# A change to a kernel

A Trainium2 kernel in raw Bass for eight cores. Each change is traced through the code before it is run; then its result is given, and at the end why.

## The inputs

From the reference program:

~~~python
kernel_name = 'mk_seq_preln_d1_jaxref_1024_325dd4'
def setup_inputs(seed: int = 0):
    np.random.seed(seed)
    _w = jnp.asarray
    def _L0_attn_setup():
        import jax, jax.numpy as jnp
        import numpy as np
        DIM = 1024
        HEADS = 16
        GROUPS = 4
        DIM_HEAD = 64
        INNER = HEADS * DIM_HEAD
        KV_DIM = 2 * DIM_HEAD * GROUPS
        B, N = (4, 2048)
        EPS = 1e-06
        def _layernorm(x, scale, bias, eps=EPS):
            mu = jnp.mean(x, axis=-1, keepdims=True)
            var = jnp.mean(jnp.square(x - mu), axis=-1, keepdims=True)
            return (x - mu) * jax.lax.rsqrt(var + eps) * scale + bias
        key = jax.random.key(seed)
        ks = jax.random.split(key, 10)
        lecun = lambda k, shape: jax.random.normal(k, shape, jnp.float32) * (1.0 / np.sqrt(shape[0]))
        return {'x': jax.random.normal(ks[0], (B, N, DIM), jnp.float32), 'ln_scale': jnp.ones((DIM,), jnp.float32), 'ln_bias': jnp.zeros((DIM,), jnp.float32), 'Wq': lecun(ks[1], (DIM, INNER)), 'Wkv': lecun(ks[2], (DIM, KV_DIM)), 'qn_scale': jnp.ones((DIM_HEAD,), jnp.float32), 'qn_bias': jnp.zeros((DIM_HEAD,), jnp.float32), 'kn_scale': jnp.ones((DIM_HEAD,), jnp.float32), 'kn_bias': jnp.zeros((DIM_HEAD,), jnp.float32), 'Wout': lecun(ks[3], (INNER, DIM))}
    _L0_attn_in = _L0_attn_setup()
    def _L0_ffn_setup():
        import jax, jax.numpy as jnp
        import numpy as np
        EMBED_DIM = 1024
        HIDDEN = 4 * EMBED_DIM
        BATCH, SEQ = (4, 4096)
        EPS = 1e-05
        def _quant_weight(w):
            s = jnp.clip(jnp.mean(jnp.abs(w)), EPS, None)
            wq = jnp.clip(jnp.round(w / s), -1.0, 1.0) * s
            return w + jax.lax.stop_gradient(wq - w)
        def _quant_act(x):
            scale = 127.0 / jnp.clip(jnp.max(jnp.abs(x), axis=-1, keepdims=True), EPS, None)
            xq = jnp.clip(jnp.round(x * scale), -128.0, 127.0) / scale
            return x + jax.lax.stop_gradient(xq - x)
        def _bitlinear(x, w):
            return jnp.einsum('bsi,oi->bso', _quant_act(x), _quant_weight(w))
        key = jax.random.key(seed)
        k1, k2, k3 = jax.random.split(key, 3)
        x = jax.random.normal(k1, (BATCH, SEQ, EMBED_DIM), dtype=jnp.float32)
        w1 = jax.random.normal(k2, (HIDDEN, EMBED_DIM), dtype=jnp.float32) * (1.0 / np.sqrt(EMBED_DIM))
        w2 = jax.random.normal(k3, (EMBED_DIM, HIDDEN), dtype=jnp.float32) * (1.0 / np.sqrt(HIDDEN))
        return {'x': x, 'w1': w1, 'w2': w2}
    _L0_ffn_in = _L0_ffn_setup()
    _d = {
        "L0_attn_x": _L0_attn_in["x"],
        "L0_attn_ln_scale": _L0_attn_in["ln_scale"],
        "L0_attn_ln_bias": _L0_attn_in["ln_bias"],
        "L0_attn_Wq": _L0_attn_in["Wq"],
        "L0_attn_Wkv": _L0_attn_in["Wkv"],
        "L0_attn_qn_scale": _L0_attn_in["qn_scale"],
        "L0_attn_qn_bias": _L0_attn_in["qn_bias"],
        "L0_attn_kn_scale": _L0_attn_in["kn_scale"],
        "L0_attn_kn_bias": _L0_attn_in["kn_bias"],
        "L0_attn_Wout": _L0_attn_in["Wout"],
        "L0_ffn_w1": _L0_ffn_in["w1"],
        "L0_ffn_w2": _L0_ffn_in["w2"],
    }
    _x0 = _d["L0_attn_x"]
    _d["L0_attn_x"] = jax.random.normal(jax.random.fold_in(jax.random.key(seed), 1), (16, 2048, 1024), dtype=_x0.dtype)
    del _x0
    return _d
~~~

## The kernel

This version passes the check below. Parts that the changes do not touch are left out, as marked.

~~~python
import numpy as np
import ml_dtypes
from contextlib import ExitStack
import concourse.bass as bass
import concourse.mybir as mybir
from concourse.bass_utils import run_bass_kernel_spmd
from concourse.alu_op_type import AluOpType as OP
F32 = mybir.dt.float32
BF16 = mybir.dt.bfloat16
F16 = mybir.dt.float16
F8 = mybir.dt.float8e4
AF = mybir.ActivationFunctionType
AX = mybir.AxisListType
NSEQ, N, D, NH, NG, DH, HID = 2, 2048, 1024, 16, 4, 64, 4096
NT = NSEQ * N // 128
NB = NSEQ * N // 512
RND = 1536.0
TABLES = "natural_log_exp_and_others"
SLOTS = {"SG": 6, "SH": 4, "LK": 8, "LX": 4, "LAO": 2, "OUT": 4, "SPL": 4}
DMA = ("CONST", "SG", "SH", "LK", "LX", "LAO", "AOS", "OUT", "SPL", "LXT", "WRO", "WRQ", "WQS", "WOS")
TILES = {1: (0, 2), 2: (2, 6), 3: (6, 10), 4: (10, 14), 5: (14, 18), 6: (18, 22), 7: (22, 26), 8: (26, 32)}
STAGE = {2: 3, 3: 7, 4: 11, 5: 15, 6: 19}
FIRST = 36
PE_JOBS = ("XT", "KV", "KT", "Q", "QT", "AT", "WO", "YT", "F1", "HT", "F2", "WS")
def by_act(m, r):
    return r % 2 == 1 and (m == 1 or r < 10)
def chunk(j):
    return 10 + j if j < 6 else j - 6
class Plan:
    def __init__(self):
        self.order = {e: [] for e in ("pe", "act", "dve", "pool", "sp")}
        self.count = {}
        self.value = {}
        self.bank = {}
        self.due = []
        self.now = 0
    def put(self, engine, kind, *ix):
        name = kind + (str(ix[-1] % SLOTS[kind]) if kind in SLOTS else "")
        self.count[name] = self.count.get(name, 0) + 1
        self.value[(kind, *ix)] = (name, self.count[name] * (16 if kind in DMA else 1))
        self.order[engine].append((kind, *ix))
        if kind in PE_JOBS:
            self.bank[(kind, *ix)] = len(self.bank)
    def at(self, delay, engine, kind, *ix):
        self.due.append((self.now + delay, engine, kind, *ix))
    def flush(self, until=None):
        left = []
        for k, (when, *job) in enumerate(self.due):
            if until is not None and tuple(until) in self.value:
                left = left + self.due[k:]
                break
            if when <= self.now or until is not None:
                self.put(*job)
            else:
                left.append((when, *job))
        self.due = left
    def need(self, *job):
        if job not in self.value:
            self.flush(until=job)
        assert job in self.value, job
def make_plan():
    pl = Plan()
    put, at = pl.put, pl.at
    def lk(b):
        for T in range(4 * b, 4 * b + 4):
            put("sp", "LK", T)
    def bn(b):
        for T in range(4 * b, 4 * b + 4):
            put("dve", "BN", T)
    def x_in(b):
        lk(b)
        bn(b)
    def tick():
        pl.now += 1
        pl.flush()
    def x_norm(b):
        put("act", "RX", b)
        if b < 4:
            put("dve", "NM", b)
        for T in range(4 * b, 4 * b + 4):
            put("act" if b < 4 else "dve", "XN", T)
    def xt(b, j):
        put("pe", "XT", b, j)
        put("act" if b < 4 else "dve", "XTE", b, j)
    def kv(T):
        put("pe", "KV", T)
        put("act", "KVE", T)
        put("pool", "KSQ", T)
        if T % 4:
            put("dve", "KRD", T - 1)
    def k_hat(b):
        if b > 0:
            put("sp", "SPL", b)
        put("dve", "KRD", 4 * b + 3)
        put("act", "RK", b)
        for T in range(4 * b, 4 * b + 4):
            put("pool", "KN", T)
    def kt(b):
        put("pe", "KT", b)
        put("dve", "KTE", b)
    def q(T, h):
        if T >= 2:
            pl.need("QN", T - 2)
        put("pe", "Q", T, h)
        put("dve", "QE", T, h)
        if h == 1:
            put("pool", "QSQ", T)
            at(2, "dve", "QRD", T)
            at(3, "act", "RQ", T)
            at(4, "dve", "QN", T)
    def qt(T):
        pl.need("QN", T)
        put("pe", "QT", T)
        put("dve", "QTE", T)
    def lao(T):
        put("sp", "LAO", T)
    def at_(T):
        put("pe", "AT", T)
        put("dve", "ATE", T)
    def wo(T, h):
        pl.need("LX", T)
        if T and h == 0:
            pl.need("YQ", T - 1)
        put("pe", "WO", T, h)
        put("dve", "WOE", T, h)
        if h == 1:
            put("dve", "BN3", T)
            at(2, "act", "R3", T)
            at(3, "dve", "YQ", T)
    def yt(T):
        pl.need("YQ", T)
        put("pe", "YT", T)
        put("dve", "YTE", T)
    def f1(T, n):
        if T and n == 0:
            pl.need("HQ", T - 1)
        put("pe", "F1", T, n)
        put("dve", "F1E", T, n)
        if n == 7:
            at(1, "act", "GEL", T)
            at(2, "dve", "HQ", T)
    def ht(T, j):
        pl.need("HQ", T)
        put("pe", "HT", T, j)
        put("dve", "HTE", T, j)
    def f2(T, h, k):
        if k == 0:
            put("pe", "F2", T, h)
        else:
            pl.order["pe"].append(("F2+", T, h, k))
        if k == 3:
            put("dve", "F2E", T, h)
            if h == 1:
                put("sp", "OUT", T)
                if T + 4 < NT:
                    at(1, "sp", "LX", T + 4)
    def F1(T):
        return [(2.0, f1, T, n) for n in range(8)]
    def F2(T):
        return [(2.0, f2, T, h, k) for h in (0, 1) for k in range(4)]
    def HT(T):
        return [(0.6, ht, T, j) for j in range(4)]
    def Q(T):
        return [(2.0, q, T, h) for h in (0, 1)]
    def WO(T):
        return [(2.0, wo, T, h) for h in (0, 1)]
    def sg_user(i):
        if i < 2:
            return ("dve", "WKC", i)
        if i < 6:
            return ("pool", "WQC", i - 2)
        if i < 10:
            return ("act", "WOC", i - 6)
        if i < 42:
            m, r = 1 - (i - 10) // 16, (i - 10) % 16
            return ("act", "WA", m, r) if by_act(m, r) else ("dve", "WD", m, r)
        return ("dve", "WT", 0, i - 42)
    def weights(i):
        if i < 58:
            job = sg_user(i)
            if job[1] == "WQC":
                put("dve", "WQM", job[2])
            put(*job)
            if job[1] == "WQC" and job[2] == 3:
                put("sp", "WQS", 0)
            if job[1] == "WOC" and job[2] == 3:
                put("sp", "WOS", 0)
            if i in (25, 41):
                put("pe", "WS", job[2])
                put("dve", "WSE", job[2])
        else:
            put("dve", "WT", 1, i - 58)
        if 6 <= i < 37 or 43 <= i < 53:
            put("sp", "SG", i + 5)
        if 55 <= i < 71:
            put("sp", "SH", i - 55)
    put("pool", "ONES", 0)
    x_in(0)
    put("sp", "CONST", 0)
    x_norm(0)
    put("dve", "BND", 0)
    put("act", "BNA", 0)
# ... lines 203 to 221 left out
    for T in range(4):
# ... lines 223 to 232 left out
    for j in range(4):
        xt(2, j)
    weights(3)
    x_norm(3)
    k_hat(1)
    weights(4)
    weights(5)
    kv(8)
    kv(9)
    kt(1)
    kv(10)
    kv(11)
    put("sp", "SG", 8)
    put("sp", "SG", 9)
    put("sp", "SG", 10)
    xt(3, 0)
    q(0, 0)
    xt(3, 1)
    q(0, 1)
    tick()
    xt(3, 2)
    q(1, 0)
    tick()
    xt(3, 3)
    k_hat(2)
    tick()
    q(1, 1)
    tick()
    kv(12)
    qt(0)
    kv(13)
    tick()
    kt(2)
    q(2, 0)
    kv(14)
    tick()
    q(2, 1)
    kv(15)
    tick()
    qt(1)
    k_hat(3)
    tick()
    q(3, 0)
    tick()
    q(3, 1)
    tick()
    qt(2)
    kt(3)
    lk(4)
    tick()
    tick()
    tick()
    qt(3)
    bn(4)
    stream = 6
    for p in range(NB + 1):
        jobs = []
        if p == 0:
            for b in range(4, 8):
                jobs += [(0.0, x_norm, b)]
                if b < 7:
                    jobs += [(0.0, x_in, b + 1)]
                jobs += [(0.6, xt, b, 0), (0.6, xt, b, 1)]
                if b > 4:
                    jobs += [(0.0, k_hat, b - 1)]
                jobs += [(0.6, xt, b, 2), (0.6, xt, b, 3)]
                if b > 4:
                    jobs += [(0.6, kt, b - 1)]
                jobs += [(2.0, kv, T) for T in range(4 * b, 4 * b + 4)]
            jobs += [(0.0, k_hat, 7)]
        A = 4 * (p + 1)
        if p < 2:
            jobs += [(0.0, put, "sp", "LXT", p + 1)]
            jobs += Q(A) + [(0.6, kt, 7)] * (p == 0) + Q(A + 1) + [(0.6, qt, A)] + Q(A + 2) + [(0.6, qt, A + 1)] + Q(A + 3)
            jobs += [(0.6, qt, A + 2), (0.6, qt, A + 3)]
            if p == 1:
                jobs += [(0.0, put, "sp", "WRO", 1), (0.0, lao, 0), (0.0, lao, 1)]
                jobs += [(0.0, put, "sp", "LX", t) for t in range(4)]
                jobs += [(0.0, None)]
        if p:
            for T in range(*TILES[p]):
                if T == 0:
                    jobs += [(0.6, at_, 0)] + WO(0)
                jobs += [(0.6, yt, T)]
                if T + 1 < NT:
                    jobs += [(0.6, at_, T + 1)] + WO(T + 1)
                stage = STAGE.get(p) == T
                if stage:
                    jobs += [(0.0, put, "sp", "WRQ", p), (0.0, put, "sp", "LXT", p + 1)]
                jobs += F1(T)
                if stage:
                    jobs += HT(T - 1) + Q(A) + Q(A + 1) + Q(A + 2) + [(0.6, qt, A)] + Q(A + 3)
                    jobs += [(0.0, put, "sp", "WRO", p), (0.6, qt, A + 1), (0.6, qt, A + 2)] + F2(T - 1)[:4] + [(0.6, qt, A + 3)]
                    jobs += [(0.0, lao, T + 2)] + F2(T - 1)[4:]
                else:
                    if T + 2 < NT:
                        jobs += [(0.0, lao, T + 2)]
                    if T:
                        jobs += HT(T - 1) + F2(T - 1)
            if p == NB:
                jobs += HT(NT - 1) + F2(NT - 1)
        total = sum(j[0] for j in jobs)
        pos, spent, granted = 0, 0.0, 0.0
        bonus = 5.0
        base = (total - (TILES[p][1] - TILES[p][0]) * bonus if 0 < p < NB else total) / 64
        hold = [k for k, j in enumerate(jobs) if j[1] is None]
        if hold:
            early = sum(j[0] for j in jobs[:hold[0]])
            base, then = early / (FIRST - 4), (total - early - bonus) / (64 - FIRST)
        for k in range(64):
            pl.now += 1
            gelu = any(d[2] == "GEL" and d[0] <= pl.now for d in pl.due)
            pl.flush()
            if hold and k == FIRST:
                jobs.pop(hold[0])
                base, granted = then, spent
            while stream < min(74, 6 + (68 * (64 * p + k)) // (64 + FIRST)):
                weights(stream)
                stream += 1
            granted += base + (bonus if gelu and 0 < p < NB else 0.0)
            mid = spent if 1 < p < NB and k == 0 else (spent + granted) / 2
            last = k == 63
            if p < NB:
                i = 128 * p + 2 * k
                for kt2 in (i, i + 1):
                    put("pe", "S", kt2)
                    put("act", "EXP", kt2)
            while pos < len(jobs) and jobs[pos][1] and spent + jobs[pos][0] / 2 < mid:
                cost, fn, *args = jobs[pos]
                fn(*args)
                spent += cost
                pos += 1
            if p < NB or (p == NB and k == 0):
                for kt2 in (128 * p + 2 * k - 2, 128 * p + 2 * k - 1):
                    if kt2 >= 0:
# ... lines 368 to 370 left out
                        if kt2 % 128 == 127:
                            put("sp", "AOS", kt2 // 128)
            while pos < len(jobs) and jobs[pos][1] and (last or spent + jobs[pos][0] / 2 < granted):
                cost, fn, *args = jobs[pos]
                fn(*args)
                spent += cost
                pos += 1
        assert pos == len(jobs)
# ... lines 379 to 382 left out
    def __init__(self, q, plan, sems):
        self.q, self.plan, self.sems, self.passed = q, plan, sems, {}
    def wait_ge(self, *job):
        name, value = self.plan.value[job]
        if self.passed.get(name, 0) < value:
            self.q.wait_ge(self.sems[name], value)
            self.passed[name] = value
def build_program(detect_races=True):
# ... lines 391 to 394 left out
    x_in = nc.dram_tensor("x", [NSEQ * N, D], F32, kind="ExternalInput").ap()
    wq_in = nc.dram_tensor("wq", [D, D], F32, kind="ExternalInput").ap()
    wkv_in = nc.dram_tensor("wkv", [D, 512], F32, kind="ExternalInput").ap()
    wout_in = nc.dram_tensor("wout", [D, D], F32, kind="ExternalInput").ap()
    w1t_in = nc.dram_tensor("w1t", [D, HID], F32, kind="ExternalInput").ap()
    w2t_in = nc.dram_tensor("w2t", [HID, D], F32, kind="ExternalInput").ap()
    ln2_in = nc.dram_tensor("ln2", [128, 16], F32, kind="ExternalInput").ap()
    qkn_in = nc.dram_tensor("qkn", [128, 4], F32, kind="ExternalInput").ap()
    qkr_in = nc.dram_tensor("qkr", [128, 256], F32, kind="ExternalInput").ap()
    idb_in = nc.dram_tensor("idb", [128, 128], BF16, kind="ExternalInput").ap()
    idh_in = nc.dram_tensor("idh", [128, 128], F16, kind="ExternalInput").ap()
    ones_in = nc.dram_tensor("ones", [128, 128], F32, kind="ExternalInput").ap()
    y_out = nc.dram_tensor("y", [NSEQ * N, D], F32, kind="ExternalOutput").ap()
    scr_x = nc.dram_tensor("scr_x", [NB, 128, 4096], BF16).ap()
    scr_ao = nc.dram_tensor("scr_ao", [NB, 128, 4096], BF16).ap()
    scr_wq = nc.dram_tensor("scr_wq", [128, 8192], BF16).ap()
    scr_wo = nc.dram_tensor("scr_wo", [128, 8192], BF16).ap()
    def sb(name, width, dt):
        return es.enter_context(nc.sbuf_tensor(name, [128, width], dt))[:]
    W1f = sb("W1", 8 * HID, F8)
    W1 = W1f.rearrange("p (c w) -> p c w", w=HID)
    WOB = W1f.bitcast(BF16)[:, 8192:16384]
    W2f = sb("W2", 32 * D, F8)
    W2 = W2f.rearrange("p (c w) -> p c w", w=D)
    WR = sb("WR", 8192, BF16)
    WRc = WR.rearrange("p (c w) -> p c w", w=D)
    K = sb("K", 2 * 2 * N, BF16).rearrange("p (s g n) -> p s g n", s=2, g=2)
    V = sb("V", 2 * 4 * 16 * 65, BF16).rearrange("p (s g k d) -> p s g k d", s=2, g=4, k=16)
    QB = [sb(f"QB{i}", 4096, BF16) for i in range(2)]
    QBc = [a.rearrange("p (c w) -> p c w", w=512) for a in QB]
    WKV = QBc[1]
    Pf = sb("P", 4 * 1024, BF16)
    P = Pf.rearrange("p (k w) -> p k w", w=1024)
    AOf = sb("AO", 4 * 1024, BF16)
    AO = AOf.rearrange("p (t w) -> p t w", w=1024)
    XS = sb("XS", 2 * 1024, F32).rearrange("p (k w) -> p k w", w=1024)
    XSb = XS.rearrange("p k w -> p (k w)").bitcast(BF16)
    AOL = XSb[:, 0:2048].rearrange("p (k w) -> p k w", w=1024)
    AOT = XSb[:, 2048:4096].rearrange("p (k c w) -> p k c w", k=2, c=8)
    XQ = sb("XQ", 1024, F32)
    X2 = sb("X2", 4 * 1024, F32).rearrange("p (k w) -> p k w", w=1024)
    XC = sb("XC", 1024, F32)
    YB = sb("YB", 1024, F32)
    YQ = YB.bitcast(F16)[:, 0:1024]
    YT = YB.bitcast(BF16)[:, 1024:2048].rearrange("p (c w) -> p c w", w=128)
    KR = YB.rearrange("p (k w) -> p k w", w=256)
    KS = XC.rearrange("p (k w) -> p k w", w=256)
    H = sb("H", HID, F32)
    HQ = sb("HQ", HID, F16)
    XN = HQ.bitcast(BF16).rearrange("p (t w) -> p t w", w=1024)
    HT = sb("HT", HID, BF16)
    HTc = HT.rearrange("p (c w) -> p c w", w=128)
    XT = [a.rearrange("p (c w) -> p c w", w=512) for a in (QB[0], HT, Pf, HT, XSb, HT, XSb, HT)]
    SG = [W2f.bitcast(F32)[:, 2048 * k:2048 * k + 2048] for k in range(4)] + \
        [H[:, 2048 * k:2048 * k + 2048] for k in range(2)]
    SH = [SG[4], SG[5], HQ.bitcast(F32), HT.bitcast(F32)]
    XK = [X2[:, k] for k in range(4)] + [W1f.bitcast(F32)[:, 1024 * k:1024 * k + 1024] for k in range(4)]
    QH = sb("QH", 2 * 1024, BF16).rearrange("p (k w) -> p k w", w=1024)
    KH = XC.bitcast(BF16)[:, 1024:2048].rearrange("p (t w) -> p t w", w=256)
# ... lines 454 to 460 left out
    def col(name, width):
        cols[name] = sb("s_" + name, width, F32)
        return cols[name]
# ... lines 464 to 469 left out
    mvx = col("mvx", 2 * NT)
    rx = col("rx", NT)
    nmx = col("nmx", 16)
# ... lines 473 to 487 left out
    PS = es.enter_context(nc.psum_tensor("PS", [128, 2 * 1024], F32))[:].rearrange("p (k w) -> p k w", w=1024)
    PV = es.enter_context(nc.psum_tensor("PV", [128, 1024], F32))[:]
    PA = es.enter_context(nc.psum_tensor("PA", [128, 1024], F32))[:]
    PVr = PV.rearrange("p (r w) -> p r w", w=512)
    def bank(dt, *job):
        k = pl.bank[job] % 2
        return PA[:, 512 * k:512 * k + 512] if dt == F32 else \
            PA.bitcast(dt)[:, 1024 * k:1024 * k + 1024]
    CONSUMER = {"XT": "XTE", "KV": "KVE", "KT": "KTE", "Q": "QE", "QT": "QTE", "AT": "ATE", "WO": "WOE",
                "YT": "YTE", "F1": "F1E", "HT": "HTE", "F2": "F2E", "WS": "WSE"}
    by_bank = {n: job for job, n in pl.bank.items()}
    sems = {name: es.enter_context(nc.semaphore("m_" + name)) for name in pl.count}
    vseq = es.enter_context(nc.semaphore("vseq"))
    aseq = es.enter_context(nc.semaphore("aseq"))
    blk = es.enter_context(nc.Block())
    def stages(T):
        return max([2] + [p + 1 for p in STAGE if STAGE[p] + 2 <= T])
    @blk.sync
    def _(q):
        sp = Queue(q, pl, sems)
        for kind, *ix in pl.order["sp"]:
# ... lines 509 to 512 left out
            elif kind == "SG":
# ... lines 514 to 521 left out
                elif 16 <= i < 42:
                    m, r = 1 - (i - 16) // 16, (i - 16) % 16
                    sp.wait_ge("WA" if by_act(m, r) else "WD", m, r)
                elif i >= 48:
                    sp.wait_ge("WT", 0, i - 48)
# ... lines 527 to 540 left out
            elif kind == "SH":
# ... lines 542 to 547 left out
                    sp.wait_ge("XT", 7, 3)
                else:
                    sp.wait_ge("SPL", 7)
                    sp.wait_ge("KV", 31)
                q.dma_start(out=SH[r % 4].rearrange("p (c w) -> p c w", w=1024),
                            in_=w2t_in[256 * r:256 * r + 256].rearrange("(c p) w -> p c w", p=128)
                            ).then_inc(sems[f"SH{r % 4}"], 16)
            elif kind == "LK":
                T, = ix
                if T >= 8:
                    sp.wait_ge("XN", T // 4 * 4 - 5)
                q.dma_start(out=XK[T % 8], in_=x_in[128 * T:128 * T + 128]).then_inc(sems[f"LK{T % 8}"], 16)
            elif kind == "LX":
                T, = ix
                if T >= 4:
                    sp.wait_ge("OUT", T - 4)
                else:
                    sp.wait_ge("XN", 31)
                q.dma_start(out=X2[:, T % 4], in_=x_in[128 * T:128 * T + 128]).then_inc(sems[f"LX{T % 4}"], 16)
            elif kind == "AOS":
                p, = ix
                sp.wait_ge("NRM", 8 * p + 7)
                q.dma_start(out=scr_ao[p], in_=AOf).then_inc(sems["AOS"], 16)
            elif kind == "LAO":
                T, = ix
# ... lines 573 to 576 left out
                q.dma_start(out=AOL[:, T % 2], in_=scr_ao[T // 4, :, 1024 * (T % 4):1024 * (T % 4) + 1024]
                            ).then_inc(sems[f"LAO{T % 2}"], 16)
            elif kind == "SPL":
                b, = ix
                sp.wait_ge("XTE", b, 3)
                q.dma_start(out=scr_x[b], in_=(None, HT, Pf, HT, XSb, HT, XSb, HT)[b]).then_inc(sems[f"SPL{b % 4}"], 16)
            elif kind == "LXT":
                b, = ix
                sp.wait_ge("SPL", b)
                if b == 1:
                    sp.wait_ge("KV", 31)
# ... lines 588 to 602 left out
            elif kind == "WRQ":
                p, = ix
                sp.wait_ge("WO", STAGE[p] + 1, 1)
                q.dma_start(out=WR, in_=scr_wq).then_inc(sems["WRQ"], 16)
            elif kind == "OUT":
                T, = ix
                sp.wait_ge("F2E", T, 1)
                q.dma_start(out=y_out[128 * T:128 * T + 128], in_=X2[:, T % 4]).then_inc(sems[f"OUT{T % 4}"], 16)
        for T in range(NT - 4, NT):
            sp.wait_ge("OUT", T)
    @blk.tensor
    def _(q):
        pe = Queue(q, pl, sems)
        def free(kind, *ix):
            n = pl.bank[(kind, *ix)]
            if n >= 2:
                was, *wix = by_bank[n - 2]
                pe.wait_ge(CONSUMER[was], *wix)
        q.wait_ge(sems["CONST"], 96)
        for kind, *ix in pl.order["pe"]:
# ... lines 623 to 653 left out
            elif kind == "XT":
                b, j = ix
                free("XT", b, j)
                pe.wait_ge("XN", 4 * b + 3)
                o = bank(BF16, "XT", b, j)
                for c in (0, 1):
# ... lines 660 to 663 left out
            elif kind == "KV":
                T, = ix
# ... lines 666 to 702 left out
            elif kind == "QT":
                T, = ix
# ... lines 705 to 711 left out
            elif kind == "AT":
                T, = ix
# ... lines 714 to 720 left out
            elif kind == "WO":
# ... lines 722 to 726 left out
                for c in range(8):
                    ins = q.matmul(out=o, lhsT=AOT[:, T % 2, c], rhs=WRc[:, c, 512 * h:512 * h + 512],
                                   start=(c == 0), stop=(c == 7))
                ins.then_inc(sems["WO"], 1)
            elif kind == "YT":
                T, = ix
# ... lines 733 to 739 left out
            elif kind == "F1":
# ... lines 741 to 748 left out
                ins.then_inc(sems["F1"], 1)
            elif kind == "HT":
                T, j = ix
                free("HT", T, j)
                pe.wait_ge("HQ", T)
                o = bank(F16, "HT", T, j)
                for c in range(8):
                    ins = q.transpose(out=o[:, 128 * c:128 * c + 128],
                                      in_=HQ[:, 1024 * j + 128 * c:1024 * j + 128 * c + 128], identity=idh)
                ins.then_inc(sems["HT"], 1)
            elif kind in ("F2", "F2+"):
                T, h, k = (*ix, 0) if kind == "F2" else ix
                if k == 0:
                    free("F2", T, h)
                    pe.wait_ge("HTE", T, 3)
                    pe.wait_ge("WT", 1, 15)
                o = bank(F32, "F2", T, h)
                for c in range(8 * k, 8 * k + 8):
                    ins = q.matmul(out=o, lhsT=HTc[:, c], rhs=W2[:, c, 512 * h:512 * h + 512],
                                   start=(c == 0), stop=(c == 31))
                if k == 3:
                    ins.then_inc(sems["F2"], 1)
            elif kind == "WS":
                m, = ix
                free("WS", m)
                pe.wait_ge("WA", m, 15 if m else 9)
                pe.wait_ge("WD", m, 14 if m else 15)
                o = bank(F32, "WS", m)
                q.matmul(out=o[:, 0:16], lhsT=ones, rhs=wsum[:, 16 * m:16 * m + 16],
                         start=True, stop=True).then_inc(sems["WS"], 1)
    @blk.scalar
    def _(q):
        act = Queue(q, pl, sems)
        seq = [0]
        def then(ins):
            ins.then_inc(aseq, 1)
            seq[0] += 1
            q.wait_ge(aseq, seq[0])
        q.preload_act_table_set(TABLES)
        act.wait_ge("ONES", 0)
        for kind, *ix in pl.order["act"]:
            if kind == "EXP":
# ... lines 791 to 794 left out
                act.wait_ge("BNE", 0)
                act.wait_ge("SPL", 2)
                act.wait_ge("KV", 11)
                q.activation(out=P[:, i % 4], in_=PS[:, i % 2], func=AF.Exp, bias=nbnd[:, 0:1],
                             scale=0.125).then_inc(sems["EXP"], 1)
            elif kind == "GEL":
                T, = ix
                q.preload_act_table_set("gelu_and_others")
                act.wait_ge("F1E", T, 7)
                q.activation(out=H, in_=H, func=AF.Gelu).then_inc(sems["GEL"], 1)
                q.preload_act_table_set(TABLES)
            elif kind == "BNA":
                act.wait_ge("BND", 0)
                q.preload_act_table_set("sqrt_and_others")
                q.activation(out=gsum[:, 6:8], in_=gsum[:, 1:3], func=AF.Sqrt).then_inc(sems["BNA"], 1)
                q.preload_act_table_set(TABLES)
            elif kind == "RX":
                b, = ix
                act.wait_ge("BN", 4 * b + 3)
                v = mvx[:, 8 * b:8 * b + 8].rearrange("p (t k) -> p t k", k=2)[:, :, 1]
                o = rx[:, 4 * b:4 * b + 4]
                then(q.activation(out=o, in_=v, func=AF.Ln, bias=cst[:, 0:1], scale=float(1.0 + 1e-6)))
                q.activation(out=o, in_=o, func=AF.Exp, scale=-0.5).then_inc(sems["RX"], 1)
            elif kind == "XN":
                T, = ix
                b, t = divmod(T, 4)
                act.wait_ge("NM", b)
                if b:
                    act.wait_ge("XT", b - 1, 3)
                q.activation(out=XN[:, t], in_=XK[T % 8], func=AF.Identity, bias=nmx[:, T:T + 1],
                             scale=rx[:, T:T + 1]).then_inc(sems["XN"], 1)
            elif kind == "XTE":
                b, j = ix
                act.wait_ge("XT", b, j)
                if j == 0 and b == 3:
                    act.wait_ge("SPL", 1)
                    act.wait_ge("KV", 7)
                o = bank(BF16, "XT", b, j)
                xn = XT[b]
                for k in (0, 1):
                    c = 2 * j + k
                    ins = q.activation(out=xn[:, c], in_=o[:, 512 * k:512 * k + 512], func=AF.Identity,
                                       bias=ln2[:, 8 + c:9 + c], scale=ln2[:, c:c + 1])
                ins.then_inc(sems["XTE"], 1)
            elif kind == "KVE":
                T, = ix
# ... lines 841 to 846 left out
                q.activation(out=V[:, s, :, kt, 0:64], in_=o[:, 256:512].rearrange("p (g d) -> p g d", d=64),
                             func=AF.Copy)
                q.activation(out=KR[:, T % 4], in_=o[:, 0:256], func=AF.Copy).then_inc(sems["KVE"], 1)
            elif kind == "RK":
                b, = ix
                act.wait_ge("KRD", 4 * b + 3)
                o = rk[:, 16 * (b % 2):16 * (b % 2) + 16]
                then(q.activation(out=o, in_=ssk[:, 16 * (b % 2):16 * (b % 2) + 16], func=AF.Ln,
                                  bias=cst[:, 1:2], scale=1.0 / 64))
                q.activation(out=o, in_=o, func=AF.Exp, scale=-0.5).then_inc(sems["RK"], 1)
            elif kind == "RQ":
                T, = ix
                act.wait_ge("QRD", T)
                o = rq[:, 16 * (T % 2):16 * (T % 2) + 16]
                then(q.activation(out=o, in_=ssq[:, 16 * (T % 2):16 * (T % 2) + 16], func=AF.Ln,
                                  bias=cst[:, 1:2], scale=1.0 / 64))
                q.activation(out=o, in_=o, func=AF.Exp, scale=-0.5).then_inc(sems["RQ"], 1)
            elif kind == "R3":
                T, = ix
                act.wait_ge("BN3", T)
                o = r3[:, T:T + 1]
                then(q.activation(out=o, in_=mv3[:, 2 * T + 1:2 * T + 2], func=AF.Ln, bias=cst[:, 2:3]))
                q.activation(out=o, in_=o, func=AF.Exp, scale=-0.5).then_inc(sems["R3"], 1)
            elif kind == "WOC":
                i, = ix
                act.wait_ge("SG", 6 + i)
                q.activation(out=WOB[:, 2048 * i:2048 * i + 2048], in_=SG[i],
                             func=AF.Copy).then_inc(sems["WOC"], 1)
            elif kind == "WA":
                m, r = ix
# ... lines 877 to 879 left out
                q.activation(out=w, in_=w, func=AF.Abs,
                             accum_out=wsum[:, 16 * m + r:16 * m + r + 1]).then_inc(sems["WA"], 1)
    @blk.gpsimd
    def _(q):
        pool = Queue(q, pl, sems)
        for kind, *ix in pl.order["pool"]:
# ... lines 886 to 897 left out
            elif kind == "KSQ":
                T, = ix
                pool.wait_ge("KVE", T)
                if T >= 2:
                    pool.wait_ge("KRD", T - 2)
                q.tensor_tensor(out=KS[:, T % 2], in0=KR[:, T % 4], in1=KR[:, T % 4],
                                op=OP.mult).then_inc(sems["KSQ"], 1)
            elif kind == "KN":
                T, = ix
# ... lines 907 to 916 left out
            elif kind == "QSQ":
                T, = ix
# ... lines 919 to 924 left out
    def _(q):
        dve = Queue(q, pl, sems)
        seq = [0]
        def then(ins):
            ins.then_inc(vseq, 1)
            seq[0] += 1
            q.wait_ge(vseq, seq[0])
        for kind, *ix in pl.order["dve"]:
# ... lines 933 to 967 left out
                                            op0=OP.mult, op1=OP.add))
                q.tensor_scalar(out=nbnd, in0=gsum[:, 0:1], scalar1=-0.125 * 1.02, scalar2=-0.5,
                                op0=OP.mult, op1=OP.add).then_inc(sems["BNE"], 1)
            elif kind == "BN":
                T, = ix
                dve.wait_ge("LK", T)
                if T >= 2:
                    dve.wait_ge("BN", T - 2)
                st = bst[:, T % 2]
                q.bn_stats(out=st[:, 0:6], in_=XK[T % 8][:, 0:512])
                then(q.bn_stats(out=st[:, 6:12], in_=XK[T % 8][:, 512:1024]))
                q.bn_aggr(out=mvx[:, 2 * T:2 * T + 2], in_=st).then_inc(sems["BN"], 1)
            elif kind == "NM":
                b, = ix
                dve.wait_ge("RX", b)
                m = mvx[:, 8 * b:8 * b + 8].rearrange("p (t k) -> p t k", k=2)[:, :, 0]
                q.scalar_tensor_tensor(out=nmx[:, 4 * b:4 * b + 4], in0=m, scalar=-1.0, in1=rx[:, 4 * b:4 * b + 4],
                                       op0=OP.mult, op1=OP.mult).then_inc(sems["NM"], 1)
            elif kind == "XN":
                T, = ix
                b, t = divmod(T, 4)
                dve.wait_ge("RX", b)
                dve.wait_ge("BN", T)
                if b:
                    dve.wait_ge("XT", b - 1, 3)
                q.tensor_scalar(out=XN[:, t], in0=XK[T % 8], scalar1=mvx[:, 2 * T:2 * T + 1],
                                scalar2=rx[:, T:T + 1], op0=OP.subtract, op1=OP.mult).then_inc(sems["XN"], 1)
            elif kind == "XTE":
                b, j = ix
                dve.wait_ge("XT", b, j)
                if j == 0 and b == 4:
                    dve.wait_ge("QN", 3)
                elif j == 0:
                    dve.wait_ge("SPL", b - 2)
                    dve.wait_ge("KV", 4 * b - 5)
                o = bank(BF16, "XT", b, j)
                xn = XT[b]
                for k in (0, 1):
                    c = 2 * j + k
                    ins = q.tensor_scalar(out=xn[:, c], in0=o[:, 512 * k:512 * k + 512], scalar1=ln2[:, c:c + 1],
                                          scalar2=ln2[:, 8 + c:9 + c], op0=OP.mult, op1=OP.add)
                ins.then_inc(sems["XTE"], 1)
            elif kind == "KRD":
                T, = ix
                dve.wait_ge("KSQ", T)
                k = T // 4 % 2 * 16 + T % 4 * 4
                q.tensor_reduce(out=ssk[:, k:k + 4], in_=KS[:, T % 2].rearrange("p (g d) -> p g d", d=64),
                                axis=AX.X, op=OP.add).then_inc(sems["KRD"], 1)
            elif kind == "KTE":
                b, = ix
# ... lines 1018 to 1023 left out
            elif kind == "QE":
# ... lines 1025 to 1028 left out
                if T >= 4:
                    dve.wait_ge("SPL", 6)
                    dve.wait_ge("KV", 27)
                if T >= 12:
                    dve.wait_ge("WO", STAGE[T // 4 - 1] + 1, 1)
                q.tensor_copy(out=XS[:, T % 2, 512 * h:512 * h + 512],
                              in_=bank(F32, "Q", T, h)).then_inc(sems["QE"], 1)
            elif kind == "QRD":
                T, = ix
# ... lines 1038 to 1041 left out
            elif kind == "QN":
                T, = ix
# ... lines 1044 to 1050 left out
            elif kind == "QTE":
                T, = ix
# ... lines 1053 to 1060 left out
            elif kind == "ATE":
                T, = ix
                dve.wait_ge("AT", T)
                dve.wait_ge("QN", 4 * stages(T) + 3)
                if T >= 2:
                    dve.wait_ge("WO", T - 2, 1)
                q.tensor_copy(out=AOT[:, T % 2], in_=bank(BF16, "AT", T).rearrange("p (c w) -> p c w", w=128)
                              ).then_inc(sems["ATE"], 1)
            elif kind == "WOE":
                T, h = ix
                dve.wait_ge("WO", T, h)
                dve.wait_ge("LX", T)
                q.tensor_tensor(out=X2[:, T % 4, 512 * h:512 * h + 512], in0=bank(F32, "WO", T, h),
                                in1=X2[:, T % 4, 512 * h:512 * h + 512], op=OP.add).then_inc(sems["WOE"], 1)
            elif kind == "BN3":
                T, = ix
# ... lines 1077 to 1086 left out
            elif kind == "YQ":
                T, = ix
# ... lines 1089 to 1103 left out
            elif kind == "YTE":
                T, = ix
# ... lines 1106 to 1119 left out
            elif kind == "HQ":
                T, = ix
                dve.wait_ge("GEL", T)
                dve.wait_ge("WSE", 1)
                if T >= 1:
                    dve.wait_ge("HQ", T - 1)
                    dve.wait_ge("HT", T - 1, 3)
                else:
                    dve.wait_ge("XT", 7, 3)
# ... lines 1129 to 1136 left out
            elif kind == "HTE":
                T, j = ix
                dve.wait_ge("HT", T, j)
                if T >= 1:
                    dve.wait_ge("F2", T - 1, 1)
                else:
                    dve.wait_ge("SPL", 7)
                q.tensor_scalar(out=HT[:, 1024 * j:1024 * j + 1024], in0=bank(F16, "HT", T, j), scalar1=-RND,
                                scalar2=None, op0=OP.add).then_inc(sems["HTE"], 1)
            elif kind == "F2E":
                T, h = ix
                dve.wait_ge("F2", T, h)
                dve.wait_ge("HQ", T)
                q.scalar_tensor_tensor(out=X2[:, T % 4, 512 * h:512 * h + 512], in0=bank(F32, "F2", T, h),
# ... lines 1151 to 1176 left out
            elif kind == "WSE":
# ... lines 1178 to 1185 left out
                q.tensor_scalar(out=r[:, 4:5], in0=r[:, 1:2], scalar1=-0.5, scalar2=None,
                                op0=OP.mult).then_inc(sems["WSE"], 1)
            elif kind == "WD":
                m, r = ix
                dve.wait_ge("SG", 26 - 16 * m + r)
                dve.wait_ge("ONES", 0)
                q.tensor_reduce(out=wsum[:, 16 * m + r:16 * m + r + 1], in_=SG[(26 - 16 * m + r) % 6], axis=AX.X,
                                op=OP.add, apply_absolute_value=True).then_inc(sems["WD"], 1)
            elif kind == "WT":
                m, r = ix
                dve.wait_ge("WSE", m)
                if m == 0:
                    if r >= 6:
                        dve.wait_ge("SG", 42 + r)
                    dve.wait_ge("WOS", 0)
                    dve.wait_ge("XN", 31)
                    src = SG[r % 6]
                    r = chunk(r)
                else:
                    dve.wait_ge("SH", r)
                    dve.wait_ge("WT", 0, 15)
                    src = SH[r % 4]
                dst = W1[:, r // 2, 2048 * (r % 2):2048 * (r % 2) + 2048] if m == 0 else \
                    W2f[:, 2048 * r:2048 * r + 2048]
                then(q.tensor_scalar(out=dst, in0=src, scalar1=wred[:, 16 * m + 4:16 * m + 5], scalar2=None,
# ... lines 1211 to 1213 left out
    es.close()
    return nc
def head_order():
    out = []
    for c in range(8):
        a = c if c < 4 else c + 4
        out += list(range(64 * a, 64 * a + 64)) + list(range(64 * a + 256, 64 * a + 320))
    return np.array(out)
def make_inmaps(L):
    x = np.ascontiguousarray(np.asarray(L["L0_attn_x"], dtype=np.float32))
# ... lines 1224 to 1226 left out
    shared = dict(
# ... lines 1228 to 1235 left out
        qkn=np.ascontiguousarray(np.stack([np.tile(a, 2) for a in norms], axis=1)),
        qkr=np.ascontiguousarray(np.tile(np.concatenate(norms)[None], (128, 1))),
# ... lines 1238 to 1247 left out
def kernel(**inputs):
    nc = build_program()
    maps = make_inmaps(inputs)
    res = run_bass_kernel_spmd(nc, maps, core_ids=list(range(8)))
    out = np.empty((16, N, D), dtype=np.float32)
    for core in range(8):
        out[2 * core:2 * core + 2] = res.results[core]["y"].reshape(NSEQ, N, D)
    return out
~~~

## The check

Each version is built for the chip and then run in the instruction-level simulator with its race detector on. The run must end, and the outputs must be finite and agree with the reference within bounds. A version can fail by a data race, a semaphore race, a deadlock, NaN or inf, wrong values, a read of memory that it has not written, or a refusal by the build. The simulator fills memory that was never written with NaN and refuses most reads of bytes that still belong to an earlier tile. The race detector takes semaphore waits and drains, with what follows from them, as order. Queue order serves between TensorE's matmuls and transposes, except in the row-tile case below; on another engine it does not order a compute instruction's write after an earlier compute instruction's read, whatever the distance. It also counts as data races, when nothing orders them, two engines on one PSUM bank and 32-partition quadrant, reads included; two matmuls from different row tiles of one tiling mode into one bank and quadrant; and two Pool instructions in which different Q7 cores both read or both write the same 16 partitions, the cores being counted from each operand's start partition. A wait on an engine's compute instruction covers its earlier compute instructions. Most reads of SBUF or PSUM bytes last written under another tensor's name are refused, padding included.

## Change 1, to the kernel above

~~~diff
--- before.py
+++ after.py
@@ -18,12 +18,12 @@
 TABLES = "natural_log_exp_and_others"
 SLOTS = {"SG": 6, "SH": 4, "LK": 8, "LX": 4, "LAO": 2, "OUT": 4, "SPL": 4}
 DMA = ("CONST", "SG", "SH", "LK", "LX", "LAO", "AOS", "OUT", "SPL", "LXT", "WRO", "WRQ", "WQS", "WOS")
-TILES = {1: (0, 2), 2: (2, 6), 3: (6, 10), 4: (10, 14), 5: (14, 18), 6: (18, 22), 7: (22, 26), 8: (26, 32)}
-STAGE = {2: 3, 3: 7, 4: 11, 5: 15, 6: 19}
-FIRST = 36
+TILES = {1: (0, 3), 2: (3, 7), 3: (7, 11), 4: (11, 15), 5: (15, 19), 6: (19, 23), 7: (23, 27), 8: (27, 32)}
+STAGE = {2: 4, 3: 8, 4: 12, 5: 16, 6: 20}
+FIRST = 24
 PE_JOBS = ("XT", "KV", "KT", "Q", "QT", "AT", "WO", "YT", "F1", "HT", "F2", "WS")
 def by_act(m, r):
-    return r % 2 == 1 and (m == 1 or r < 10)
+    return r % 4 != 3 if m else r % 2 == 1 and r < 10
 def chunk(j):
     return 10 + j if j < 6 else j - 6
 class Plan:
@@ -77,6 +77,8 @@
         put("act", "RX", b)
         if b < 4:
             put("dve", "NM", b)
+        xn(b)
+    def xn(b):
         for T in range(4 * b, 4 * b + 4):
             put("act" if b < 4 else "dve", "XN", T)
     def xt(b, j):
@@ -92,6 +94,10 @@
         if b > 0:
             put("sp", "SPL", b)
         put("dve", "KRD", 4 * b + 3)
+        k_hat2(b)
+    def gap(cost):
+        return (cost, list)
+    def k_hat2(b):
         put("act", "RK", b)
         for T in range(4 * b, 4 * b + 4):
             put("pool", "KN", T)
@@ -175,6 +181,8 @@
             m, r = 1 - (i - 10) // 16, (i - 10) % 16
             return ("act", "WA", m, r) if by_act(m, r) else ("dve", "WD", m, r)
         return ("dve", "WT", 0, i - 42)
+    def pace(step):
+        return 20 + step if step < 22 else 42 + (step - 22) // 2
     def weights(i):
         if i < 58:
             job = sg_user(i)
@@ -254,52 +262,71 @@
     q(1, 0)
     tick()
     xt(3, 3)
+    weights(6)
+    weights(7)
     k_hat(2)
     tick()
     q(1, 1)
     tick()
     kv(12)
     qt(0)
+    weights(8)
     kv(13)
     tick()
     kt(2)
     q(2, 0)
+    weights(9)
     kv(14)
     tick()
     q(2, 1)
     kv(15)
     tick()
+    weights(10)
+    weights(11)
     qt(1)
     k_hat(3)
     tick()
     q(3, 0)
+    weights(12)
+    weights(13)
     tick()
     q(3, 1)
+    weights(14)
     tick()
     qt(2)
     kt(3)
     lk(4)
+    weights(15)
+    weights(16)
     tick()
+    weights(17)
     tick()
+    weights(18)
     tick()
     qt(3)
     bn(4)
-    stream = 6
+    weights(19)
+    stream = 20
     for p in range(NB + 1):
         jobs = []
         if p == 0:
             for b in range(4, 8):
-                jobs += [(0.0, x_norm, b)]
+                jobs += [(0.0, put, "act", "RX", b)] + [gap(1.5)] + [(0.0, xn, b)]
+                if b > 4:
+                    jobs += [(0.0, put, "dve", "KRD", 4 * b - 1), (0.0, put, "sp", "SPL", b - 1)]
                 if b < 7:
-                    jobs += [(0.0, x_in, b + 1)]
-                jobs += [(0.6, xt, b, 0), (0.6, xt, b, 1)]
+                    jobs += [(0.0, lk, b + 1)]
+                jobs += [gap(2.0), (0.6, xt, b, 0), (0.6, xt, b, 1)]
                 if b > 4:
-                    jobs += [(0.0, k_hat, b - 1)]
+                    jobs += [(0.0, k_hat2, b - 1)]
                 jobs += [(0.6, xt, b, 2), (0.6, xt, b, 3)]
+                if b < 7:
+                    jobs += [(0.0, bn, b + 1)]
+                jobs += [(2.0, kv, 4 * b), (2.0, kv, 4 * b + 1)]
                 if b > 4:
                     jobs += [(0.6, kt, b - 1)]
-                jobs += [(2.0, kv, T) for T in range(4 * b, 4 * b + 4)]
-            jobs += [(0.0, k_hat, 7)]
+                jobs += [(2.0, kv, 4 * b + 2), (2.0, kv, 4 * b + 3)]
+            jobs += [gap(2.0), (0.0, put, "dve", "KRD", 31), (0.0, put, "sp", "SPL", 7), gap(2.0), (0.0, k_hat2, 7)]
         A = 4 * (p + 1)
         if p < 2:
             jobs += [(0.0, put, "sp", "LXT", p + 1)]
@@ -311,21 +338,27 @@
                 jobs += [(0.0, None)]
         if p:
             for T in range(*TILES[p]):
+                new = p > 1 and T == TILES[p][0]
                 if T == 0:
                     jobs += [(0.6, at_, 0)] + WO(0)
+                if new:
+                    jobs += [(0.0, lao, T + 1)]
                 jobs += [(0.6, yt, T)]
-                if T + 1 < NT:
-                    jobs += [(0.6, at_, T + 1)] + WO(T + 1)
+                out = [(0.6, at_, T + 1)] + WO(T + 1) if T + 1 < NT else []
+                if not new:
+                    jobs += out
                 stage = STAGE.get(p) == T
                 if stage:
                     jobs += [(0.0, put, "sp", "WRQ", p), (0.0, put, "sp", "LXT", p + 1)]
                 jobs += F1(T)
+                if new:
+                    jobs += out
                 if stage:
                     jobs += HT(T - 1) + Q(A) + Q(A + 1) + Q(A + 2) + [(0.6, qt, A)] + Q(A + 3)
                     jobs += [(0.0, put, "sp", "WRO", p), (0.6, qt, A + 1), (0.6, qt, A + 2)] + F2(T - 1)[:4] + [(0.6, qt, A + 3)]
                     jobs += [(0.0, lao, T + 2)] + F2(T - 1)[4:]
                 else:
-                    if T + 2 < NT:
+                    if T + 2 < NT and T + 2 < 4 * p:
                         jobs += [(0.0, lao, T + 2)]
                     if T:
                         jobs += HT(T - 1) + F2(T - 1)
@@ -346,11 +379,11 @@
             if hold and k == FIRST:
                 jobs.pop(hold[0])
                 base, granted = then, spent
-            while stream < min(74, 6 + (68 * (64 * p + k)) // (64 + FIRST)):
+            while stream < min(74, pace(64 * p + k)):
                 weights(stream)
                 stream += 1
             granted += base + (bonus if gelu and 0 < p < NB else 0.0)
-            mid = spent if 1 < p < NB and k == 0 else (spent + granted) / 2
+            mid = spent if 1 < p and k == 0 else (spent + granted) / 2
             last = k == 63
             if p < NB:
                 i = 128 * p + 2 * k
@@ -554,9 +587,11 @@
                             ).then_inc(sems[f"SH{r % 4}"], 16)
             elif kind == "LK":
                 T, = ix
-                if T >= 8:
+                if T >= 16:
+                    sp.wait_ge("XN", T // 4 * 4 - 1 if T >= 20 else 11)
+                elif T >= 8:
                     sp.wait_ge("XN", T // 4 * 4 - 5)
-                q.dma_start(out=XK[T % 8], in_=x_in[128 * T:128 * T + 128]).then_inc(sems[f"LK{T % 8}"], 16)
+                q.dma_start(out=XK[T % (8 if T < 16 else 4)], in_=x_in[128 * T:128 * T + 128]).then_inc(sems[f"LK{T % 8}"], 16)
             elif kind == "LX":
                 T, = ix
                 if T >= 4:
@@ -771,8 +806,8 @@
             elif kind == "WS":
                 m, = ix
                 free("WS", m)
-                pe.wait_ge("WA", m, 15 if m else 9)
-                pe.wait_ge("WD", m, 14 if m else 15)
+                pe.wait_ge("WA", m, 14 if m else 9)
+                pe.wait_ge("WD", m, 15)
                 o = bank(F32, "WS", m)
                 q.matmul(out=o[:, 0:16], lhsT=ones, rhs=wsum[:, 16 * m:16 * m + 16],
                          start=True, stop=True).then_inc(sems["WS"], 1)
@@ -821,7 +856,7 @@
                 act.wait_ge("NM", b)
                 if b:
                     act.wait_ge("XT", b - 1, 3)
-                q.activation(out=XN[:, t], in_=XK[T % 8], func=AF.Identity, bias=nmx[:, T:T + 1],
+                q.activation(out=XN[:, t], in_=XK[T % (8 if T < 16 else 4)], func=AF.Identity, bias=nmx[:, T:T + 1],
                              scale=rx[:, T:T + 1]).then_inc(sems["XN"], 1)
             elif kind == "XTE":
                 b, j = ix
@@ -974,8 +1009,8 @@
                 if T >= 2:
                     dve.wait_ge("BN", T - 2)
                 st = bst[:, T % 2]
-                q.bn_stats(out=st[:, 0:6], in_=XK[T % 8][:, 0:512])
-                then(q.bn_stats(out=st[:, 6:12], in_=XK[T % 8][:, 512:1024]))
+                q.bn_stats(out=st[:, 0:6], in_=XK[T % (8 if T < 16 else 4)][:, 0:512])
+                then(q.bn_stats(out=st[:, 6:12], in_=XK[T % (8 if T < 16 else 4)][:, 512:1024]))
                 q.bn_aggr(out=mvx[:, 2 * T:2 * T + 2], in_=st).then_inc(sems["BN"], 1)
             elif kind == "NM":
                 b, = ix
@@ -990,7 +1025,7 @@
                 dve.wait_ge("BN", T)
                 if b:
                     dve.wait_ge("XT", b - 1, 3)
-                q.tensor_scalar(out=XN[:, t], in0=XK[T % 8], scalar1=mvx[:, 2 * T:2 * T + 1],
+                q.tensor_scalar(out=XN[:, t], in0=XK[T % (8 if T < 16 else 4)], scalar1=mvx[:, 2 * T:2 * T + 1],
                                 scalar2=rx[:, T:T + 1], op0=OP.subtract, op1=OP.mult).then_inc(sems["XN"], 1)
             elif kind == "XTE":
                 b, j = ix
@@ -1198,7 +1233,7 @@
                     if r >= 6:
                         dve.wait_ge("SG", 42 + r)
                     dve.wait_ge("WOS", 0)
-                    dve.wait_ge("XN", 31)
+                    dve.wait_ge("XN", 15)
                     src = SG[r % 6]
                     r = chunk(r)
                 else:
~~~

### Trace

1. The hunks, in diff order.
   - `TILES`, `STAGE`, `FIRST` shift. `by_act` gives m=1 rows with r%4≠3 to Act.
   - `xn` and `k_hat2` are split out; `gap` and `pace` are new.
   - `weights(6)`..`weights(19)` move into the head.
   - The p=0 job list is reordered: RX/XN, KRD/SPL, LK/BN, KT.
   - At a `new` tile, WO(T+1) follows F1(T) and `lao` moves.
   - The stream rate becomes `pace`, and `mid` for p=8 changes.
   - LK, BN and both XN forms use X2 slots 0..3 from T=16.
   - WS waits change; WT m=0 waits XN 15 instead of XN 31.

2. Plan helpers. `gap` stores `(cost, list)`. `list` is truthy, so the scheduler calls `list()` and adds the cost; only `None` matches `hold`. `xn` is a closure that exists before `x_norm` is first called. Each wait is safe from deadlock if its target is put earlier in the global order, so the steps below check that.

3. XK slots. T=16..19 land in X2[0..3], last held by T=8..11. `sp.wait_ge("XN", ... else 11)` covers them: XN 11 follows NM 2, RX 2 and BN 11, so the BN reads are covered as well. T=20 waits XN 19, T=28 waits XN 27. In the jobs, `lk(b+1)` comes after `xn(b)`, so the target is already put. Semaphore names stay `LK{T%8}`: T=20 adds to LK4, whose earlier value was consumed by BN 12, itself ordered before XN 15. Every reader changed its index the same way (bn_stats twice, activation, tensor_scalar). LX 0..3 still waits XN 31 before refilling X2.

4. Can the XN counter be met by the wrong increments? Act makes 0..15 and Vector 16..31. XN 16 waits XT 3,3, whose matmul side waited XN 15. That chain orders the two engines.

5. WT m=0 with `dve.wait_ge("XN", 15)`. W1f holds XK[4..7] in bytes 0..16383, used last by T=12..15. XN 15 completes after BN 15 through RX, so both the Act and the Vector reads are ordered before the write. WOB occupies bytes 16384..32767 and is guarded by `WOS`. Nothing after T=15 uses W1f as XK.

6. WA/WD. For m=1 Act takes 12 rows, the last being r=14; Vector takes 3, 7, 11, 15. WS waits WA 14 and WD 15, which are the last of each. For m=0 the last ones are 9 and 15, as waited. Is a destroyed slot reused? WA takes Abs in place, while WT r<6 rereads SG 36..41, which are m=0 r=10..15: all `WD`, read-only. The SG refill wait calls `by_act` itself, so it follows the new split. Lines 877 to 879 are left out.

7. Stream. The head now puts `weights(6)`..`weights(19)`, and stream starts at 20, which leaves no hole or repeat. Each `weights(i)` with 6 ≤ i < 37 or 43 ≤ i < 53 puts SG i+5, which waits the user i−1, put earlier. For i≥42 the put is at step 2i−60: WT 0,0 at step 24, SH 0 at 50, SH 2 at 54, SH 3 at 56, the last WT 1,15 at 86.

8. Does SH 3 wait for an SPL 7 that sits later on the same SP queue? The p=0 cost is 13.9 + 3×14.5 + 4 (gaps) + 19 = 80.4, so `base` = 1.256. XT 7,3 needs granted > 48.5, which is k=38. KV 31 needs > 56.4, k=44. SPL 7 follows the first tail gap at spent 59.4, k=47. SH 2 at 54 and SH 3 at 56 come after these, so this suspected deadlock does not occur; the margin is nine steps.

9. H, HQ and HT as SH slots against the FFN. WT 1,15 is put at step 86, which is p=1 k=22. The `None` hold releases at k=24, so F1E, HQ and HTE come later on Vector. Only WT's first instruction runs through `then`; F1E waits `WT` 1,15, so WT's reads are ordered before the later writes.
   Early p=1 jobs cost 18.4 against a grant of 0.92 per step for 24 steps; they reach the hold in time.

10. KRD/KN/KT. KRD 4b−1 is put after `xn(b)` and before KV 4b, once per block (k_hat(3) gives 15, the tail gives 31). KSQ 4b+1 waits KRD 4b−1, already put. RK b−1 and KN follow before KVE 4b on Act. ssk slot reuse: KRD 4b follows KSQ 4b, KVE 4b on Act, and thereby RK b−2. KT b−1 now sits between KV 4b+1 and 4b+2, after its KN. The KN and KVE waits are left out, but the put order they would need is kept. SPL b−1 stays before XTE b+1 needs it. BN b+1 comes after lk b+1 and before RX b+1.

11. LAO by hand.
    - p=1: 0, 1, then 2 (T=0) and 3 (T=1); T=2 gives 4<4, none.
    - p=2: `new` T=3 gives 4, then 5; stage T=4 gives 6; T=5 gives 7; T=6 none.
    - p=3: 8, 9, 10, 11. p=7: 24..27. p=8: 28..31.
    
    Each appears once, in order. scr_ao block p−1 is stored by AOS at k=0, and `mid = spent` keeps jobs out before it, now for p=8 too, where `lao(28)` is first.

12. Stage tiles. TILES[2] starts at 3 and STAGE[2]=4, so the stage tile is never `new`; WO 5 precedes WRQ 2, which waits WO 5,1. AOL/AOT share XS with Q: LAO 5 is consumed by AT 5 before Q(12), and QE waits WO 5. LAO 6 comes after QT 15; `stages(6)` = 3, and ATE 6 waits QN 15. p=6 gives STAGE 20 and TILES start 19, with the same shape.

13. `new` order. T=3: YT 3 needs YQ 3, made by WO(3) at T=2 in p=1. F1(3) reads YT before YQ 4 exists. WO(4) needs LX 4, put after F2(0) at T=1. X2 slots 3 and 0 differ. p=8 ends with HT(31) and F2(31).

14. Weighing. No wait was found whose target comes later, and no buffer reuse was left unguarded. The riskiest access is WT m=0 writing W1f while blocks 4..7 still load x, closed by `XK[T % (8 if T < 16 else 4)]` with `wait_ge("XN", 15)`; next is SH 3 behind SPL 7, closed by the counts of step 8. Residual risk lies in the omitted waits. A pass is the forecast.

Verdict before the run: it passes the check (chance of passing: 85 in 100).

### Result

The version deadlocked.

~~~text
DeadlockException: Deadlock detected!
simulate(): machine quiescent with 5 timeline(s) still parked — deadlock:
  Core 0: DVE waits for PE, PE waits for DVE.
  Core 0: DVE is stuck at I-27476 (EventSemaphore, just before kernel.py:1165): m_HT (Sem186) is 105 and must be >= 108. PE I-19218 (Matmult, kernel.py:791) would add 1, but comes 8 instructions after I-19210, where PE is stuck; 22 more instructions would add to it.
  Core 0: PE is stuck at I-19210 (EventSemaphore, just before kernel.py:791): m_WOE (Sem176) is 57 and must be >= 58. DVE I-27488 (TensorTensor, kernel.py:1108) would add 1, but comes 12 instructions after I-27476, where DVE is stuck; 6 more instructions would add to it.
  Core 0: PL is stuck at I-27793 (EventSemaphore, just after kernel.py:957): barrier_Pool_Activation_PE_DVE_SP_gather (Sem96) is 0 and must be >= 4. ACT I-27784 (Drain, just after kernel.py:840) would add 1, but comes 33 instructions after I-23959, where ACT is stuck; 3 more instructions would add to it.
  Core 0: ACT is stuck at I-23959 (EventSemaphore, just before kernel.py:903): m_BN3 (Sem177) is 28 and must be >= 29. DVE I-27497 (TensorReduce, kernel.py:1120) would add 1, but comes 21 instructions after I-27476, where DVE is stuck; 3 more instructions would add to it.
  Core 0: SP is stuck at I-472 (EventSemaphore, just before kernel.py:645): m_F2E (Sem189) is 52 and must be >= 54. DVE I-27513 (TensorScalarPtr, kernel.py:1185) would add 1, but comes 37 instructions after I-27476, where DVE is stuck; 11 more instructions would add to it.
~~~

## Trying a fix

HT counts 4T+j+1 and WOE 2T+h+1. DVE waits in `HQ` 27 for HT 26,3 (108; 105 is HT 26,0). PE, at HT 26,1, wants the bank of WO 28,1, so WOE 28,1 (58), which DVE holds behind HQ 27. `at(2, "dve", "HQ", T)` is flushed two steps after F1 27,7; by then HT 26,3 must be put. The change puts `out` (4.6) between `F1(T)` and `HT(T - 1)` (2.4). Passes 2 to 7 get 5.0 extra at a due GEL. Pass 8 does not: its jobs total 211.8, so 3.31 per step, and 7.0 does not fit. ACT (BN3 28) and SP (F2E 26,1) only follow. HQ must come after HT 26,3. Keeping `out` before F1 in pass 8 alone supplies it, leaving the executed orders of passes 2 to 7.

~~~diff
--- before.py
+++ after.py
@@ -346,5 +346,5 @@
                 jobs += [(0.6, yt, T)]
                 out = [(0.6, at_, T + 1)] + WO(T + 1) if T + 1 < NT else []
-                if not new:
+                if not new or p == NB:
                     jobs += out
                 stage = STAGE.get(p) == T
@@ -352,5 +352,5 @@
                     jobs += [(0.0, put, "sp", "WRQ", p), (0.0, put, "sp", "LXT", p + 1)]
                 jobs += F1(T)
-                if new:
+                if new and p < NB:
                     jobs += out
                 if stage:
~~~

After F1 27,7 spending exceeds the grant by at most 1.0, and HT 26,3 needs 2.1 more: 3.1 against 3.31, so it is put before HQ 27. Tiles 28 to 31 have the same margin. LAO 28 still follows AOS 7, and AT 28 follows LAO 28 in the plan. WO 28 before F1 27 is the order of the other tiles. The remaining risk is a race in the tail that the deadlock hid, or a left-out wait; both look small. Chance of passing: 88 in 100.

The patched version passed the check.

The pass confirms that the plan no longer deadlocks and shows no race there; it was not run on a chip. The patch cures the fault, giving up F1 27 ahead of AT 28 and WO 28. "the order of the other tiles" is false for the first tiles of passes 2 to 7. "HQ must come after HT 26,3" is stricter than the rule: HT 26,2 and HT 26,3 take the banks that HTE 26,0 and HTE 26,1 free, so it is enough that WOE 28,1 and those two evictions stand before HQ 27 in Vector's list. The first tiles of passes 2 to 7 still rest on pacing: pass 7 grants 7.16, which covers the evictions (at worst 6.5) but not always HT T−1,3 (at worst 7.7).

## Why change 1 failed

The rule is in the code: a wait blocks everything queued behind it, so a delayed job must not enter Vector's list before an eviction on Vector that the jobs it waits for need. Before the change WO(T+1) preceded F1(T), and only HT T−1,0 and HT T−1,1 with their evictions had to fit before HQ(T). Vector's queue is strict FIFO by the Trainium skill, so a chip would hang too (not run).

The trace in hindsight. Step 13 went wrong. For the moved `out` it tested YQ, LX and the X2 slots, but did not ask what is flushed between F1(T) and HT(T−1). The printed code had all of it: `at(2, "dve", "HQ", T)`, HQ's wait on `"HT", T - 1, 3`, and `free`, which ties HT T−1,1 to WOE T+1,1.

Step 2 stated a sufficient test, that each target is put earlier, and it was not applied to HQ 27. Step 8 worked the grant by hand for p=0 only. The same sum for p=8, without the bonus, puts F1 27,7 at k=4. At k=5 the grant reaches 19.86: WO 28,0 fits, but WO 28,1 needs 20.2. At k=6 HQ 27 is flushed first.

In the patched version F1 27,7 goes out at k=6 and HT 26,3 at k=7, one step before HQ 27 falls due at k=8.

Step 14's claim that no wait has a later target is therefore false. The counts in steps 8, 9 and 11 hold on recount.

To carry over. When a job list is reordered in a planner with delayed puts, check every delayed job's waits against the jobs now issued during its delay, including PSUM bank reuse, and do the pacing sum in each pass whose rate differs.
